# A change to a kernel

A Trainium2 kernel in raw Bass. Each change is traced through the code before it is run; then its result is given, and at the end why.

## The inputs

From the reference program:

~~~python
kernel_name = 'mk_decoder_preln_d1_seqx_r8_c8e0a4'
~~~

The reference program's inputs, by name, type and shape:

~~~text
x: float32 [32, 128, 128]
ctx_768: float32 [32, 128, 96]
L0_attn_Wh: float32 [128, 128]
L0_attn_bh: float32 [128]
L0_attn_Wq: float32 [128, 128]
L0_attn_bq: float32 [128]
L0_attn_Wk: float32 [128, 128]
L0_attn_bk: float32 [128]
L0_attn_Wv: float32 [128, 128]
L0_attn_bv: float32 [128]
L0_attn_beta: float32 [128]
L0_attn_ln_w: float32 [128]
L0_attn_ln_b: float32 [128]
L0_attn_Wo: float32 [128, 128]
L0_attn_bo: float32 [128]
L0_xattn_Wq: float32 [128, 1024]
L0_xattn_Wk: float32 [96, 1024]
L0_xattn_Wv: float32 [96, 1024]
L0_xattn_Wo: float32 [1024, 128]
L0_xattn_bo: float32 [128]
L0_ffn_gate_w: float32 [128, 8]
L0_ffn_sh_gate: float32 [128, 256]
L0_ffn_sh_up: float32 [128, 256]
L0_ffn_sh_down: float32 [256, 128]
L0_ffn_rt_gate: float32 [8, 128, 256]
L0_ffn_rt_up: float32 [8, 128, 256]
L0_ffn_rt_down: float32 [8, 256, 128]
~~~

## The kernel

This version passes the check below. Parts that the changes do not touch are left out, as marked.

~~~python
import itertools
from contextlib import ExitStack
import concourse.bass as bass
from concourse import mybir
F32 = mybir.dt.float32
F32R = mybir.dt.float32r
BF16 = mybir.dt.bfloat16
I32 = mybir.dt.int32
ALU = mybir.AluOpType
ACT = mybir.ActivationFunctionType
AX = mybir.AxisListType
P = 128
class Ring:
    def __init__(self, banks, ready, emptied):
        self.banks, self.ready, self.emptied = banks, ready, emptied
# ... lines 16 to 24 left out
    def made(self, name):
        return self.ready, self.index[name] + 1
# ... lines 27 to 37 left out
def decoder_layer(nc, x, ctx_in, Wh, bh, Wq, bq, Wk, bk, Wv, bv, beta, ln_w, ln_b, Wo, bo,
                  XWq, XWk, XWv, XWo, Xbo, gate_w, sh_gate, sh_up, sh_down, rt_gate, rt_up, rt_down,
                  r_scratch, routed, out):
    B, S, D = x.shape
    DE = ctx_in.shape[2]
    INNER = XWq.shape[1]
    DH = 64
    XH = INNER // DH
    AH = 16
    E, _, I = rt_gate.shape
    GB = 4
    NG = B // GB
    NC = 4
    NK = INNER // P
# ... lines 52 to 54 left out
    ROW = 2 * D + 1
# ... lines 56 to 62 left out
    with ctx:
# ... lines 64 to 76 left out
        b_hkv = sb("b_hkv", [P, 3 * D])
        beta_bc = sb("beta_bc", [P, D])
# ... lines 79 to 82 left out
        xwq_hi = sb("xwq_hi", [P, INNER], F32R)
        xwq_lo = sb("xwq_lo", [P, INNER], F32R)
        xwk_hi = sb("xwk_hi", [DE, INNER], F32R)
        xwk_lo = sb("xwk_lo", [DE, INNER], F32R)
        xwv_hi = sb("xwv_hi", [DE, INNER], F32R)
        xwv_lo = sb("xwv_lo", [DE, INNER], F32R)
# ... lines 89 to 106 left out
        x1 = sb("x1", [P, GB, D])
        stats = sb("stats", [P, 3, GB, 6])
        mv = sb("mv", [P, 3, GB, 2])
        var_eps = sb("var_eps", [P, 3, GB])
        rstd = sb("rstd", [P, 3, GB])
        qT = sb("qT", [P, 2, NK, 2 * S])
        kT = sb("kT", [P, 2, NK, 2 * S])
# ... lines 114 to 120 left out
        gate = sb("gate", [P, E])
# ... lines 122 to 124 left out
        before = sb("before", [P, P], BF16)
# ... lines 126 to 141 left out
        score = sb("score", [P, 2, GB])
        act3 = sb("act3", [P, I // P, GB * S])
        rank = sb("rank", [P, GB, E])
        row_f = sb("row_f", [P, GB])
        row_i = sb("row_i", [P, 2, GB], I32)
        record = sb("record", [P, 2, GB, ROW])
# ... lines 148 to 156 left out
        part = sb("part", [1, E, E])
        tiles_to = sb("tiles_to", [1, E])
        taken = sb("taken", [1, E + 1])
        first = sb("first", [1, E + 1])
# ... lines 161 to 168 left out
        x1n = xn
        x1n_first, gT_first = h3, h3T
        gT = qsT
        raw = x2[:].rearrange("p a b n -> p (a b n)")
        rawkvh, rawq1, rawgu = raw[:, 0:3 * D], raw[:, 3 * D:4 * D], raw[:, 4 * D:4 * D + 2 * I]
        rawq = prob[:, 0, 0:INNER]
        rawk = prob[0:DE, 0, INNER:2 * INNER]
        rawv = prob[0:DE, 1, 0:INNER]
# ... lines 177 to 191 left out
        wb_in = sem("bias_rows_landed")
# ... lines 193 to 205 left out
        w_hi = sem("cross_weights_high_part")
        w_lo = sem("cross_weights_low_part")
# ... lines 208 to 246 left out
        at_ready = sem("activation_turned")
        at_copied = sem("activation_turned_copied")
        dn_ready = sem("down_ready")
        y_done = sem("y_done")
        r1 = Ring(bank[2:6], sem("r1_made"), {"act": sem("r1_emptied_act"), "dve": sem("r1_emptied_dve")})
# ... lines 252 to 258 stand in the diff
        def unit_of_group(g):
            return g + 1 if g else 0
        def units_up_to(g):
            return g + 2
        def whole(u):
            return u >= 2
        PE_S1 = {(0, 2): "turn x", (0, 3): "project first pair", (1, 0): "project second pair",
                 (1, 1): "project q", (1, 2): "k^T v", (1, 3): "q k^T v", (2, 2): "turn gated",
                 (2, 0): "turn context", (2, 3): "output", (3, 2): "turn x1"}
        ACT_S1 = {(0, 2): "copy x^T", (1, 1): "sigmoids", (2, 2): "copy gated^T",
                  (2, 0): "context high", (3, 2): "x1^T high"}
        DVE_S1 = {(0, 0): "stats of x", (0, 1): "x normalised", (0, 2): "x^T low", (0, 3): "first pair", (1, 0): "second pair", (1, 2): "mask",
                  (1, 3): "attention", (2, 0): "gating, first half", (2, 1): "gating, second half",
# ... lines 272 to 288 stand in the diff
        PE_TAIL = {4: ["turn h"], 5: ["logits"], 6: ["gate and up 0"], 7: ["rank"], 8: ["gate and up 1"],
                   10: ["down"]}
        ACT_TAIL = {4: ["copy h^T"], 6: ["score", "tanh 0"], 8: ["tanh 1"]}
        DVE_TAIL = {3: ["normalise"], 4: ["h^T low"], 6: ["route", "activate 0"], 7: ["rows"], 8: ["activate 1"], 10: ["shared"]}
        POOL_TAIL = {2: ["rstd"], 7: ["record"], 10: ["scatter 0"], 11: ["scatter 1"], 12: ["scatter 2"],
                     13: ["scatter 3"]}
        TABLE_STEPS = (8, 9, 11)
        END_STEPS = range(9, 9 + E)
        S1_BANKS = {"turn x": [(0, "dve")], "project first pair": [(1, "dve"), (2, "dve")],
                    "project second pair": [(3, "dve"), (4, "dve")], "project q": [(5, "act")],
                    "k^T v": [(6, "dve"), (7, "dve")], "q k^T v": [(8, "dve"), (9, "dve")],
                    "turn gated": [(10, "act")], "output": [(11, "dve")], "turn context": [(13, "dve")],
                    "turn x1": [(12, "dve")]}
        def s1_banks(u, step):
            if whole(u):
                return S1_BANKS[step]
            if step == "project second pair" or (u, step) == (1, "turn context"):
                return []
            return S1_BANKS[step][:1] if step in ("k^T v", "q k^T v") else S1_BANKS[step]
        F_BANKS = {"turn h": [("h", "dve")], "logits": [("l", "dve")],
                   "gate and up 0": [("g0", "dve"), ("u0", "dve")], "rank": [("k", "dve")],
                   "gate and up 1": [("g1", "dve"), ("u1", "dve")], "down": [("d", "dve")]}
        def qk_of(n, b):
            if n == -4:
                return [("k", 0, b)]
            part = "k" if n % 2 else "q"
# ... lines 315 to 321 stand in the diff
            return 0 <= m < B
        for n in range(FIRST, LAST + 1):
            for b in range(NC):
                if live(n):
                    r1.add(("T", n, b), "act")
# ... lines 327 to 335 left out
                for unit, step in steps_at(PE_S1, S1_AT, n, b):
                    for u, engine in s1_banks(unit, step):
                        r2.add((("s1", unit), u), engine)
# ... lines 339 to 341 left out
        for step in itertools.chain.from_iterable(PE_TAIL.values()):
            for u, engine in F_BANKS[step]:
                r2.add((NG - 1, u), engine)
# ... lines 345 to 348 left out
        gu_bank = [r1.bank(("T", B - 1, NC - 1)), r1.bank(("PV", B - 1, 0))]
# ... lines 350 to 352 left out
        def _(sp):
            def load_x(g):
                sp.dma_start(xin[:, g % 2], x[GB * g:GB * g + GB].rearrange("b s d -> s b d"))\
                    .then_inc(x_in[g % 2], 16)
            def load_ctx(g):
                sp.dma_start(ctx_nat[:], ctx_in[GB * g:GB * g + GB].rearrange("b s d -> s b d"))\
                    .then_inc(c_in, 16)
            bc = lambda v: v.partition_broadcast(P)
            def load_first(half):
                two = slice(2 * half, 2 * half + 2)
# ... lines 363 to 375 stand in the diff
            sp.dma_start(rawv, XWv).then_inc(wx_in[2], 16)
            load_x(1)
            sp.dma_start(xwo[:], XWo.rearrange("(j p) n -> p j n", p=P)).then_inc(xwo_in, 16)
            sp.dma_start(gate[:], gate_w).then_inc(wm_in, 16)
            sp.dma_start(rawgu[:, 0:I], sh_gate).then_inc(wm_in, 16)
            sp.dma_start(rawgu[:, I:], sh_up).then_inc(wm_in, 16)
            sp.dma_start(sh_dn[:], sh_down.rearrange("(k p) n -> p k n", p=P)).then_inc(wm_in, 16)
            sp.wait_ge(consts, CONSTS)
            sp.dma_start(routed[E * REGION:E * REGION + P, :], blank[:]).then_inc(blank_in, 16)
            for g in range(1, NG):
                sp.wait_ge(*r2.made((("s1", unit_of_group(g - 1)), 13)))
                load_ctx(g)
                if g + 1 < NG:
                    sp.wait_ge(x1_in, units_up_to(g - 1))
                    load_x(g + 1)
            sp.wait_ge(s_ready, 4 * B)
            gu_v = rt_gu.rearrange("p (e c) -> p e c", e=E)
            sp.dma_start(gu_v[:, :, 0:I], rt_gate.rearrange("e h i -> h e i")).then_inc(wr_in, 16)
            sp.dma_start(gu_v[:, :, I:], rt_up.rearrange("e h i -> h e i")).then_inc(wr_in, 16)
            sp.dma_start(rt_dn.rearrange("p (k n) -> p k n", n=D),
                         rt_down.rearrange("e (k p) n -> p (e k) n", p=P)).then_inc(wr_in, 16)
            def load_tile(j):
                if j >= RING:
                    sp.wait_ge(out_in[j % RING], 16 * (j // RING))
                half, i = (0, j) if j < ROUND1 else (1, j - ROUND1)
                first_row = sp.value_load(row_tab[0:1, half, i:i + 1], min_val=0, max_val=E * REGION)
                sp.dma_start(rec[:, j % RING, :], routed[bass.ds(first_row, P), :]).then_inc(rec_in[j % RING], 16)
            sp.wait_ge(*r1.made(("T", B - 2, NC - 1)))
            sp.wait_ge(table, TABLE_1)
            sp.wait_ge(routed_in[0], 16 * GB * (NG // 2))
            sp.wait_ge(routed_in[1], 16 * GB * (NG // 2 - 1))
            for j in range(ROUND1):
                if j == EVEN:
                    sp.wait_ge(*r1.made(("T", B - 1, NC - 1)))
                load_tile(j)
            sp.wait_ge(blank_in, 16 * (E + 1))
            sp.wait_ge(routed_in[1], 16 * GB * (NG // 2))
            sp.wait_ge(table, TABLE_2)
# ... lines 414 to 416 left out
        def _(pool):
            def rstd_of(k, u):
                pool.wait_ge(stat_in[k], u + 1)
                of = slice(*UNITS[u][1:])
                nc.gpsimd.tensor_tensor(rstd[:, k, of], var_eps[:, k, of], neg_half[:, of], ALU.pow)\
                    .then_inc(rstd_in[k], 1)
            def normalise(dst, src, k, c, u):
                pool.wait_ge(rstd_in[k], u + 1)
                nc.gpsimd.tensor_tensor(dst, src, spread(mv[:, k, :, 0], 2, D), ALU.subtract).then_inc(centred[c], 1)
                pool.wait_ge(centred[c], u - 1)
                nc.gpsimd.tensor_tensor(dst, dst, spread(rstd[:, k], 2, D), ALU.mult).then_inc(normed[k], 1)
            def s1(u, step):
                g, b0, b1 = UNITS[u]
                of = slice(b0, b1)
                if step == "rstd of x":
                    rstd_of(0, u)
# ... lines 433 to 439 stand in the diff
                    nc.gpsimd.tensor_tensor(hb[:, of], hkv[:, of, 0:D], spread(lnb_bc[:], 1, b1 - b0), ALU.mult)\
                        .then_inc(gate_in, 1)
                if step == "rstd of attention":
                    rstd_of(1, u)
                if step == "rstd of x1":
                    rstd_of(2, u)
                if step == "residual":
                    pool.wait_ge(x1_in, u + 1)
                    nc.gpsimd.tensor_tensor(x1b[:, g % 2, of], x1[:, of], spread(xbo_bc[:], 1, b1 - b0), ALU.add)\
                        .then_inc(x1b_in, 1)
            def ffn(g, step):
                if step == "rstd":
                    pool.wait_ge(x2_in, g + 1)
                    nc.gpsimd.tensor_tensor(rstd3[:], var3[:], neg_half[:], ALU.pow).then_inc(rstd3_in, 1)
                if step == "record":
# ... lines 455 to 457 left out
                    nc.gpsimd.tensor_tensor(record[:, g % 2, :, 0:D], h3[:], spread(score[:, 1], 2, D), ALU.mult)\
                        .then_inc(rec_h, 1)
                    nc.gpsimd.iota(record[:, g % 2, :, 2 * D].bitcast(I32), [[S, GB]], base=GB * S * g,
                                   channel_multiplier=1).then_inc(rec_t, 1)
                if step.startswith("scatter"):
# ... lines 463 to 466 left out
                    for b in range(GB) if step == "scatter" else (int(step[-1]),):
                        pool.indirect_dma_start(
                            routed, bass.IndirectOffsetOnAxis(ap=row_i[:, g % 2, b:b + 1], axis=0),
                            record[:, g % 2, b, :], None).then_inc(routed_in[g % 2], 16)
            def norm_probs(m, c):
                pool.wait_ge(rec_done, 2 * m + c // 2 + 1)
                cols = slice(c * NC * S, (c + 1) * NC * S)
                view = prob[:, m % 2, cols].rearrange("p (h k) -> p h k", k=S)
                nc.gpsimd.tensor_tensor(view, view, spread(rden[:, m % 2, c * NC:(c + 1) * NC], 2, S), ALU.mult)\
# ... lines 476 to 484 left out
            for d in range(D // AH):
                pool.wait_ge(consts, CONSTS_FIRST + 2 + d)
                nc.gpsimd.affine_select(out=hm, in_=hm, compare_op=ALU.not_equal, fill=1.0, base=-AH * d,
                                        pattern=[[0, KVW // AH], [-1, AH]], channel_multiplier=1)\
                    .then_inc(consts, 1)
# ... lines 490 to 509 stand in the diff
            nc.gpsimd.iota(tile_off[:], [[P, ROUND1]], base=0, **ramp).then_inc(consts, 1)
            nc.gpsimd.memset(taken[:], 0.0).then_inc(consts, 1)
            nc.gpsimd.memset(upto[:], 1.0).then_inc(consts, 1)
# ... lines 513 to 519 stand in the diff
                        norm_probs(n, 2)
                        norm_probs(n, 3)
                    if b == 2 and live(n + 1):
# ... lines 523 to 529 stand in the diff
            def write_out(j):
                pool.wait_ge(y_done, j + 1)
                pool.indirect_dma_start(
                    out.rearrange("b s d -> (b s) d"),
                    bass.IndirectOffsetOnAxis(ap=rec[:, j % RING, 2 * D:].bitcast(I32), axis=0),
                    yo[:, j % RING, :], None, bounds_check=TOKENS - 1, oob_is_err=False)\
                    .then_inc(out_in[j % RING], 16)
            for j in range(TILES + 3):
                if 0 <= j - 3 < TILES:
                    write_out(j - 3)
                for step in POOL_TAIL.get(j, ()):
                    ffn(NG - 1, step)
# ... lines 542 to 544 left out
        def _(dve):
# ... lines 546 to 550 left out
            def stats_of(k, src, b0, b1):
                for b in range(b0, b1):
                    last = nc.vector.bn_stats(stats[:, k, b, :], src[:, b, :])
                link(last)
                for b in range(b0, b1):
                    last = nc.vector.bn_aggr(mv[:, k, b, :], stats[:, k, b, :])
                link(last)
                nc.vector.tensor_scalar(var_eps[:, k, b0:b1], mv[:, k, b0:b1, 1], EPS, None, ALU.add)\
                    .then_inc(stat_in[k], 1)
            def normalise_first(dst, src, k, u):
                dve.wait_ge(rstd_in[k], u + 1)
                for b in range(*UNITS[u][1:]):
                    last = nc.vector.tensor_scalar(dst[:, b, :], src[:, b, :], mv[:, k, b, 0:1], rstd[:, k, b:b + 1],
                                                   ALU.subtract, ALU.mult)
                last.then_inc(normed[k], 1)
            def made(ring, name):
                dve.wait_ge(*ring.made(name))
                return ring.bank(name)
            def s1(u, step):
                g, b0, b1 = UNITS[u]
                of, cols = slice(b0, b1), slice(b0 * S, b1 * S)
# ... lines 572 to 580 left out
                if step == "x^T low":
                    ps = made(r2, (name, 0))
                    dve.wait_ge(xT_hi, u + 1)
                    nc.vector.tensor_tensor(xnT_lo[:, cols], ps[:, cols], xnT_hi[:, cols].bitcast(F32), ALU.subtract)\
                        .then_inc(r2.emptied["dve"], 1)
                if step == "first pair" or (step == "second pair" and whole(u)):
                    for i in ((1, 2) if step == "first pair" else (3, 4)):
# ... lines 588 to 590 left out
                        nc.vector.tensor_tensor(hkv[:, b0 + i - 1, 0:3 * D], ps[:, 0:3 * D], b_hkv[:], ALU.add)\
                            .then_inc(r2.emptied["dve"], 1)
                if step == "mask":
                    for i in range((b1 - b0) // 2):
# ... lines 595 to 598 left out
                        last.then_inc(r2.emptied["dve"], 1)
                if step == "attention":
                    for i in range((b1 - b0) // 2):
# ... lines 602 to 610 left out
                        last.then_inc(r2.emptied["dve"], 1)
                    dve.wait_ge(*r2.freed((name, 9 if whole(u) else 8)))
# ... lines 613 to 628 left out
                if step == "x1":
# ... lines 630 to 635 left out
                    nc.vector.tensor_tensor(x1[:, of], t[:, of], spread(bo_bc[:], 1, b1 - b0), ALU.add)\
                        .then_inc(r2.emptied["dve"], 1)
# ... lines 638 to 644 left out
                if step == "context low" and u != 1:
                    ps = made(r2, (name, 13))
                    dve.wait_ge(hi_in[0], g + 1)
                    nc.vector.tensor_tensor(ctxT_lo[:, g % 2], ps[0:DE, :], ctxT_hi[:, g % 2].bitcast(F32),
                                            ALU.subtract).then_inc(r2.emptied["dve"], 1)
                if step == "x1^T low":
                    ps = made(r2, (name, 12))
                    dve.wait_ge(hi_in[1], u + 1)
                    nc.vector.tensor_tensor(xn2T_lo[:, g % 2, cols], ps[:, cols], xn2T_hi[:, g % 2, cols].bitcast(F32),
                                            ALU.subtract).then_inc(r2.emptied["dve"], 1)
            def ffn(g, step):
# ... lines 656 to 661 left out
                if step == "h^T low":
                    ps = made(r2, (g, "h"))
                    dve.wait_ge(h3_hi, g + 1)
                    nc.vector.tensor_tensor(h3T_lo[:], ps[:], h3T_hi[:].bitcast(F32), ALU.subtract)\
                        .then_inc(r2.emptied["dve"], 1)
                if step == "route":
# ... lines 668 to 671 left out
                    nc.vector.tensor_tensor(found[:], lg, spread(top[:], 2, E), ALU.is_equal)\
                        .then_inc(r2.emptied["dve"], 1)
# ... lines 674 to 678 left out
                if step in ("activate 0", "activate 1"):
# ... lines 680 to 682 left out
                    nc.vector.scalar_tensor_tensor(out=act3[:, k, :], in0=act3[:, k, :], scalar=1.0, in1=gps[:],
                                                   op0=ALU.add, op1=ALU.mult).then_inc(r2.emptied["dve"], 1)
                    ups = made(r2, (g, f"u{k}"))
                    dve.wait_ge(*r2.freed((g, f"g{k}")))
                    nc.vector.scalar_tensor_tensor(out=act3[:, k, :], in0=act3[:, k, :], scalar=0.5, in1=ups[:],
                                                   op0=ALU.mult, op1=ALU.mult).then_inc(r2.emptied["dve"], 1)
                if step == "rows":
                    dve.wait_ge(score_t, g + 1)
                    nc.vector.tensor_scalar(score[:, 1, :], score[:, 0, :], 0.5, 0.5, ALU.mult, ALU.add)\
                        .then_inc(score_in, 1)
                    ps = made(r2, (g, "k"))
                    link(nc.vector.tensor_tensor(rank[:], ps[:, 0:GB * E].rearrange("p (b e) -> p b e", e=E),
                                                 spread(next_row[:], 1, GB), ALU.add))
                    nc.vector.tensor_tensor(next_row[:], ps[:, GB * E:GB * E + E], next_row[:], ALU.add)\
                        .then_inc(r2.emptied["dve"], 1)
                    link(nc.vector.tensor_tensor(rank[:], rank[:], onehot[:], ALU.mult))
                    link(nc.vector.tensor_reduce(row_f[:], rank[:], AX.X, ALU.add))
# ... lines 700 to 702 left out
                if step == "shared":
                    ps = made(r2, (g, "d"))
                    if g >= 2:
                        dve.wait_ge(routed_in[g % 2], 16 * GB * (g // 2))
                    nc.vector.tensor_tensor(record[:, g % 2, :, D:2 * D], ps[:].rearrange("p (b n) -> p b n", n=D),
                                            x2[:, g % 2], ALU.add).then_inc(r2.emptied["dve"], 1)
                    dve.wait_ge(*r2.freed((g, "d")))
                    dve.sem_inc(rec_x, 1)
            def row_max(m, c):
                dve.wait_ge(s_ready, NC * m + c + 1)
                nc.vector.tensor_reduce(mneg[:, m % 2, c * NC:(c + 1) * NC],
                                        bank[c % 2][:].rearrange("p (h k) -> p h k", k=S), AX.X, ALU.max,
                                        negate=True).then_inc(max_done, 1)
            def reciprocal(m, j):
                dve.wait_ge(exp_done, NC * m + 2 * j + 2)
# ... lines 718 to 727 stand in the diff
                    .then_inc(r1.emptied["dve"], 1)
            def residual(m):
                g, b = m // GB, m % GB
                ps = made(r1, ("out", m))
                dve.wait_ge(x1b_in, unit_of_pair(m // 2) + 1)
                nc.vector.tensor_tensor(x2[:, g % 2, b, :], ps[:, 0:D], x1b[:, g % 2, b, :], ALU.add)\
                    .then_inc(r1.emptied["dve"], 1)
# ... lines 735 to 744 left out
            def count_tiles(tiles, compare):
                entry(nc.vector.tensor_tensor(over[:], spread(cnt[:], 2, TOKENS // P), steps[:], compare))
                entry(nc.vector.tensor_reduce(ntiles[:], over[:], AX.X, ALU.add))
                entry(nc.vector.tensor_tensor(part[:], spread(ntiles[:], 1, E), upto[:], ALU.mult))
                entry(nc.vector.tensor_reduce(tiles_to[:], part[:], AX.X, ALU.add))
                nc.vector.scalar_tensor_tensor(out=ntiles[:], in0=ntiles[:], scalar=-float(P), in1=stride[:],
                                               op0=ALU.mult, op1=ALU.add)
                entry(nc.vector.tensor_tensor(passed[:, 0:tiles, :], spread(tiles_to[:], 1, tiles),
                                              tile_no[:, 0:tiles, :], ALU.is_le))
            def fill_table(half, tiles):
                entry(nc.vector.tensor_reduce(t_expert[:, 0:tiles], passed[:, 0:tiles, :], AX.X, ALU.add))
                nc.vector.tensor_scalar(exp_tab[:, half, 0:tiles], t_expert[:, 0:tiles], float(E - 1), None, ALU.min)
                entry(nc.vector.tensor_tensor(skipped[:, 0:tiles, :], passed[:, 0:tiles, :],
                                              spread(ntiles[:], 1, tiles), ALU.mult))
                entry(nc.vector.tensor_reduce(t_row[:, 0:tiles], skipped[:, 0:tiles, :], AX.X, ALU.add))
                entry(nc.vector.scalar_tensor_tensor(out=t_row[:, 0:tiles], in0=t_row[:, 0:tiles],
                                                     scalar=first[:, 0:1], in1=tile_off[:, 0:tiles], op0=ALU.add,
# ... lines 762 to 764 left out
            def first_table():
                nc.vector.tensor_copy(first[:, 0:E], region[:])
                nc.vector.memset(first[:, E:], float(E * REGION))
                nc.vector.memset(stride[:], float(REGION))
                entry(nc.vector.scalar_tensor_tensor(out=cnt[:], in0=next_row[0:1, :], scalar=-float(P),
                                                     in1=region[:], op0=ALU.add, op1=ALU.subtract))
# ... lines 771 to 773 left out
                entry(nc.vector.tensor_tensor(cnt[:], taken[:, 1:], taken[:, 0:E], ALU.subtract))
                entry(nc.vector.scalar_tensor_tensor(out=first[:, 0:E], in0=cnt[:], scalar=float(P), in1=region[:],
                                                     op0=ALU.mult, op1=ALU.add))
                entry(nc.vector.tensor_tensor(stride[:], first[:, 1:], first[:, 0:E], ALU.subtract))
                assert entries[0] == TABLE_1
            def second_table(third):
                if third == 0:
                    entry(nc.vector.tensor_copy(tail_i[:], next_row[0:1, :]))
                    assert entries[0] == TAILS
                    entry(nc.vector.tensor_tensor(cnt[:], next_row[0:1, :], first[:, 0:E], ALU.subtract))
# ... lines 784 to 788 left out
            for n in range(FIRST, B):
                for b in range(NC):
# ... lines 791 to 796 left out
                        row_max(n + 1, b + 1)
                    if b % 2 and live(n + 1):
                        empty_v(n + 1, b // 2)
                    for piece in qk_of(n, b):
                        if qk_engine(*piece) == "dve":
# ... lines 802 to 824 stand in the diff
                        s1(u, step)
                        if u == 0 and step == "x normalised":
                            dve.wait_ge(w1_hi, 1)
                            nc.vector.tensor_tensor(wkvh_lo[:], rawkvh, wkvh_hi[:].bitcast(F32), ALU.subtract)
                            nc.vector.tensor_tensor(wq_lo[:], rawq1, wq_hi[:].bitcast(F32), ALU.subtract)\
                                .then_inc(w1_lo, 1)
                    for g, step in steps_at(DVE_F, F_AT, n, b):
                        if g == 0 and step == "route":
                            dve.wait_ge(consts, CONSTS)
                        ffn(g, step)
                    if (n, b) == (B - 2, 3):
                        dve.wait_ge(*r2.freed((NG - 2, "k")))
                        first_table()
            def activate(j):
# ... lines 839 to 842 left out
                nc.vector.scalar_tensor_tensor(out=act4[:, j % 2], in0=tanh4[:, j % 2], scalar=1.0, in1=ps[:, 0:I],
                                               op0=ALU.add, op1=ALU.mult).then_inc(act_half, 1)
                dve.wait_ge(act_half, j + 1)
                nc.vector.scalar_tensor_tensor(out=act4[:, j % 2], in0=act4[:, j % 2], scalar=0.5,
                                               in1=ps[:, I:2 * I], op0=ALU.mult, op1=ALU.mult)\
# ... lines 848 to 854 left out
            for j in range(TILES + 3):
                if 0 <= j - 1 < TILES:
                    activate(j - 1)
                if 0 <= j - 3 < TILES:
                    finish(j - 3)
                if j == 2:
                    residual(B - 1)
                for step in DVE_TAIL.get(j, ()):
                    ffn(NG - 1, step)
                if j in TABLE_STEPS:
                    if j == TABLE_STEPS[0]:
                        dve.wait_ge(*r2.freed((NG - 1, "k")))
                    second_table(TABLE_STEPS.index(j))
        @block.scalar
        def _(act):
            def made(ring, name):
                act.wait_ge(*ring.made(name))
                return ring.bank(name)
            def s1(u, step):
                g, b0, b1 = UNITS[u]
                of, cols = slice(b0, b1), slice(b0 * S, b1 * S)
                name = ("s1", u)
                if step == "copy x^T":
                    nc.scalar.copy(xnT_hi[:, cols], made(r2, (name, 0))[:, cols]).then_inc(xT_hi, 1)
                if step == "sigmoids":
                    ps = made(r2, (name, 5))
                    if u == 0:
                        act.wait_ge(bq_in, 16)
                    nc.scalar.activation(qsT[:, cols], ps[:, cols], ACT.Sigmoid, bias=bq_col[:])\
                        .then_inc(r2.emptied["act"], 1)
# ... lines 885 to 891 stand in the diff
                    nc.scalar.copy(xn2T_hi[:, g % 2, cols], made(r2, (name, 12))[:, cols]).then_inc(hi_in[1], 1)
            def ffn(g, step):
                if step == "copy h^T":
                    nc.scalar.copy(h3T_hi[:], made(r2, (g, "h"))[:])
                    nc.scalar.copy(h3T[:], r2.bank((g, "h"))[:]).then_inc(h3_hi, 1)
                if step == "score":
                    act.wait_ge(top_in, g + 1)
                    nc.scalar.activation(score[:, 0, :], top[:], ACT.Tanh, scale=0.5).then_inc(score_t, 1)
                if step in ("tanh 0", "tanh 1"):
                    k = int(step[-1])
                    ps = made(r2, (g, f"g{k}"))
                    nc.scalar.activation(act3[:, k, :], ps[:], ACT.Tanh, scale=0.5).then_inc(tanh_in, 1)
            def exp_chunk(m, c):
                act.wait_ge(max_done, NC * m + c + 1)
                for i in range(NC):
                    p = c * NC + i
# ... lines 908 to 910 left out
                last.then_inc(exp_done, 1)
            def empty_T(m, c):
                nc.scalar.copy(probT[:, m % 2, c * 512:(c + 1) * 512], made(r1, ("T", m, c))[:])\
                    .then_inc(r1.emptied["act"], 1)
            def empty_PV(m, j):
# ... lines 916 to 925 stand in the diff
                tail = act.value_load(tail_i[0:1, e:e + 1], min_val=e * REGION, max_val=e * REGION + TOKENS)
                act.dma_start(routed[bass.ds(tail, P), :], blank[:]).then_inc(blank_in, 16)
            bc = lambda v: v.partition_broadcast(P)
# ... lines 929 to 938 stand in the diff
            for n in range(FIRST, B):
                for b in range(NC):
                    if (n, b) == (-1, 2):
                        act.wait_ge(wm_in, 16 * 4)
                        nc.scalar.copy(sh_gu_hi[:], rawgu).then_inc(wm_hi, 1)
# ... lines 944 to 952 left out
                        empty_PV(n - 1, 1)
                    for u, step in steps_at(ACT_S1, S1_AT, n, b):
                        s1(u, step)
                    if (n, b) == (FIRST, 3):
                        act.wait_ge(wx_in[0], 16)
# ... lines 958 to 964 stand in the diff
                    for g, step in steps_at(ACT_F, F_AT, n, b):
                        ffn(g, step)
            for j in range(TILES + 3):
                if j < TILES:
                    act.wait_ge(ft_ready, j + 1)
                    nc.scalar.copy(recT[:, j % 2], bank[0][:, 0:P]).then_inc(ft_copied, 1)
# ... lines 971 to 976 left out
                if 0 <= j - 2 < TILES:
# ... lines 978 to 980 left out
                    nc.scalar.copy(act4T[:, j % 2], at_bank[j % 2][:, 0:I]).then_inc(at_copied, 1)
                if j < 2:
                    empty_PV(B - 1, j)
                for step in ACT_TAIL.get(j, ()):
                    ffn(NG - 1, step)
# ... lines 986 to 988 left out
        def _(pe):
# ... lines 990 to 998 left out
            def turned(name, src, b0=0, b1=GB, wide=D):
                ps = claim(r2, name)
                for b in range(b0, b1):
                    last = pe.transpose(ps[0:wide, b * S:(b + 1) * S], src[:, b, 0:wide], ident[:])
                last.then_inc(r2.ready, 1)
            def s1(u, step):
                g, b0, b1 = UNITS[u]
                cols = slice(b0 * S, b1 * S)
                name = ("s1", u)
                if step == "turn x":
                    pe.wait_ge(normed[0], u + 1)
                    turned((name, 0), xn, b0, b1)
                if step == "project first pair" or (step == "project second pair" and whole(u)):
                    pe.wait_ge(*r2.freed((name, 0)))
                    for i in ((1, 2) if step == "project first pair" else (3, 4)):
                        ps = claim(r2, (name, i))
                        b = b0 + i - 1
                        product3(ps[:, 0:3 * D], xnT_hi[:, b * S:(b + 1) * S], xnT_lo[:, b * S:(b + 1) * S], wkvh_hi[:],
                                 wkvh_lo[:]).then_inc(r2.ready, 1)
                if step == "project q":
                    product3(claim(r2, (name, 5))[:, cols], wq_hi[:], wq_lo[:], xnT_hi[:, cols], xnT_lo[:, cols])\
                        .then_inc(r2.ready, 1)
                if step == "k^T v":
                    pe.wait_ge(k_sig, u + 1)
                    for i in range((b1 - b0) // 2):
                        ps = claim(r2, (name, 6 + i))
                        for j in range(2):
                            b = b0 + 2 * i + j
# ... lines 1027 to 1029 left out
                if step == "q k^T v":
                    for i in range((b1 - b0) // 2):
                        ps = claim(r2, (name, 8 + i))
                        pe.wait_ge(*r2.freed((name, 6 + i)))
                        for j in range(2):
                            b = b0 + 2 * i + j
                            last = pe.matmul(ps[:, j * KVW:(j + 1) * KVW], qsT[:, b * S:(b + 1) * S], kvm[:, b, :],
                                             start=True, stop=True)
                        last.then_inc(r2.ready, 1)
                if step == "turn gated":
                    pe.wait_ge(normed[1], u + 1)
                    turned((name, 10), attn, b0, b1)
                if step == "output":
                    ps = claim(r2, (name, 11))
# ... lines 1044 to 1050 stand in the diff
                    last.then_inc(r2.ready, 1)
                if step == "turn context" and u != 1:
                    pe.wait_ge(c_in, 16 * (g + 1))
# ... lines 1054 to 1060 stand in the diff
                    turned((g, "h"), h3)
                if step == "logits":
                    ps = claim(r2, (g, "l"))
                    pe.wait_ge(*r2.freed((g, "h")))
                    if g == 0:
                        pe.wait_ge(wm_lo, 1)
                    for b in range(GB):
                        last = pe.matmul(ps[:, b * E:(b + 1) * E], h3T[:, b * S:(b + 1) * S], gate[:],
                                         start=True, stop=True)
                    last.then_inc(r2.ready, 1)
                if step in ("gate and up 0", "gate and up 1"):
# ... lines 1072 to 1075 left out
                if step == "rank":
# ... lines 1077 to 1088 left out
                if step == "down":
# ... lines 1090 to 1096 left out
            def scores(m, j):
                pair, cols = m // 2, slice((m % 2) * S, (m % 2) * S + S)
                if j == 0 and m % 2 == 0:
                    pe.wait_ge(*r1.freed(("q", pair, 2)))
                    pe.wait_ge(*r1.freed(("q", pair, 3)))
                    if m == 0:
                        pe.wait_ge(*r1.freed(("k", pair, 3)))
                if 2 * m + j > 0:
                    pe.wait_ge(exp_done, NC * m + 2 * j)
                for i in range(4):
                    for half in range(2):
                        rows = slice(DH * half, DH * half + DH)
# ... lines 1109 to 1112 left out
            def turn_probs(m, c):
                ps = claim(r1, ("T", m, c))
                pe.wait_ge(norm_done, NC * m + c + 1)
# ... lines 1116 to 1119 left out
            def prob_v(m, j):
                ps = claim(r1, ("PV", m, j))
                pe.wait_ge(*r1.freed(("v", m, j)))
                pe.wait_ge(*r1.freed(("T", m, 2 * j + 1)))
# ... lines 1124 to 1139 left out
            def make_qk(part, pair, i):
                ps = claim(r1, (part, pair, i))
                g = pair // 2
                cols = slice((pair % 2) * 2 * S, (pair % 2) * 2 * S + 2 * S)
                if i == 0:
                    unit, use = (unit_of_pair(pair), 12) if part == "q" else (unit_of_group(g), 13)
                    pe.wait_ge(*r2.freed((("s1", unit), use)))
                    if pair == 0:
                        pe.wait_ge(w_lo, 1 if part == "k" else 2)
                for c in range(2):
                    w = slice((2 * i + c) * P, (2 * i + c + 1) * P)
                    dst = ps[:, c * 2 * S:(c + 1) * 2 * S]
# ... lines 1152 to 1158 left out
            def make_v(m, half):
                ps = claim(r1, ("v", m, half))
                g, b = m // GB, m % GB
                keys, cols = slice(b * S, (b + 1) * S), slice(half * 512, (half + 1) * 512)
                if m == 0:
                    pe.wait_ge(w_lo, 3)
# ... lines 1165 to 1190 left out
            def expert_of(j):
                half, i = (0, j) if j < ROUND1 else (1, j - ROUND1)
# ... lines 1193 to 1263 left out
~~~

## The check

Each version is built for the chip and then run in the instruction-level simulator with its race detector on. The run must end, and the outputs must be finite and agree with the reference within bounds. A version can fail by a data race, a semaphore race, a deadlock, NaN or inf, wrong values, a read of memory that it has not written, or a refusal by the build. The simulator fills memory that was never written with NaN and refuses most reads of bytes that still belong to an earlier tile.

## Change 1, to the kernel above

~~~diff
--- before.py
+++ after.py
@@ -252,7 +252,8 @@
         r2 = Ring(bank[6:8], sem("r2_made"), {"act": sem("r2_emptied_act"), "dve": sem("r2_emptied_dve")})
         FIRST, LAST = -6, B
         UNITS = [(0, 0, 2), (0, 2, GB)] + [(g, 0, GB) for g in range(1, NG)]
-        S1_AT = [NC * FIRST, NC * FIRST + 11] + [NC * (GB * g - 6) for g in range(1, NG)]
+        FRONT = NC * FIRST
+        S1_AT = [FRONT, FRONT, -NC] + [NC * (GB * g - 6) for g in range(2, NG)]
         F_AT = [NC * (GB * g + GB) for g in range(NG - 1)]
         def unit_of_pair(pair):
             return pair if pair < 2 else pair // 2 + 1
@@ -272,17 +273,26 @@
                   (2, 1.5): "context low", (2, 3): "x1", (3, 0): "x1 normalised", (3, 2): "x1^T low"}
         POOL_S1 = {(0, 0): "rstd of x", (0, 1): "normalise x", (1, 1): "gate terms",
                    (1, 3): "rstd of attention", (2, 3): "rstd of x1", (3, 0): "normalise x1",
-                   (3, 1): "residual"}
+                   (3, 3): "residual"}
         PE_F = {(1, 3): "turn h", (2, 0): "logits", (2, 1): "gate and up 0", (2, 2): "rank",
-                (4, 1): "gate and up 1", (5, 0): "down"}
-        ACT_F = {(1, 3): "copy h^T", (2, 0): "score", (2, 1): "tanh 0", (4, 1): "tanh 1"}
+                (5, 0): "gate and up 1", (5, 1): "down"}
+        ACT_F = {(1, 3): "copy h^T", (2, 0): "score", (2, 1): "tanh 0", (5, 0): "tanh 1"}
         DVE_F = {(1, 1): "normalise", (1, 3): "h^T low", (2, 0): "route", (2, 1): "activate 0", (2, 2): "rows",
-                 (4, 1): "activate 1", (5, 0): "shared"}
-        POOL_F = {(0, 3): "rstd", (2, 3): "record", (5, 1): "scatter"}
+                 (5, 0): "activate 1", (5, 1): "shared"}
+        POOL_F = {(0, 3): "rstd", (2, 3): "record", (5, 2): "scatter"}
         L6 = F_AT[-1]
-        MOVED = {(NG - 2, "gate and up 1"): L6 + 10, (NG - 2, "tanh 1"): L6 + 10, (NG - 2, "activate 1"): L6 + 10,
-                 (NG - 2, "down"): L6 + 11, (NG - 2, "shared"): L6 + 11, (NG - 2, "scatter"): L6 + 11,
-                 (0, "turn context"): S1_AT[0] + 4, (0, "context high"): S1_AT[0] + 4, (0, "context low"): S1_AT[0] + 5}
+        LATE = {NG - 2: {4: ("normalise",), 5: ("turn h", "copy h^T", "h^T low"), 6: ("logits", "score", "route"),
+                         7: ("gate and up 0", "tanh 0", "activate 0", "rank", "rows"),
+                         8: ("gate and up 1", "tanh 1", "activate 1", "record"), 9: ("down", "shared", "scatter")}}
+        HALF = {0: ("stats of x",), 4: ("x normalised", "turn x", "copy x^T", "x^T low", "project first pair", "first pair"),
+                5: ("project q", "sigmoids"), 8: ("k^T v", "mask"), 9: ("q k^T v",), 10: ("attention",),
+                11: ("gating, first half",), 12: ("gating, second half",),
+                13: ("turn gated", "copy gated^T", "output"), 14: ("x1",), 16: ("x1 normalised",),
+                20: ("turn x1", "x1^T high", "x1^T low")}
+        MOVED = {(NG - 2, step): L6 + beat for beat, steps_ in LATE[NG - 2].items() for step in steps_}
+        MOVED.update({(1, step): FRONT + beat for beat, steps_ in HALF.items() for step in steps_})
+        MOVED.update({(0, "turn context"): FRONT + 4, (0, "context high"): FRONT + 4, (0, "context low"): FRONT + 5,
+                      (2, "turn context"): 0, (2, "context high"): 0, (2, "context low"): 1})
         def steps_at(table_, starts, n, b):
             return [(u, step) for u, a in enumerate(starts) for (slot, beat), step in table_.items()
                     if MOVED.get((u, step), a + NC * slot + int(beat)) == NC * n + b]
@@ -315,7 +325,7 @@
             pair = (n + 3) // 2 if n % 2 else (n + 2) // 2
             if not (part == "k") <= pair < B // 2:
                 return []
-            return [(part, pair, i) for i in (((), (), (0, 1), (2, 3))[b] if n == 0 else (b,))]
+            return [(part, pair, i) for i in (range(4 * (b // 3)) if n == 2 else (b,))]
         def qk_engine(part, pair, i):
             return "act" if i % 2 or (part, pair) == ("k", 0) else "dve"
         def live(m):
@@ -363,13 +373,15 @@
                 sp.dma_start(xin[:, 0, two], x[two].rearrange("b s d -> s b d")).then_inc(x0_in[half], 16)
             load_first(0)
             sp.dma_start(rawq1, Wq).then_inc(w_in, 16)
+            sp.dma_start(b_hkv[:, 0:D], bc(bh)).then_inc(wb_in, 16)
+            sp.dma_start(beta_bc[:], bc(beta)).then_inc(wb_in, 16)
             sp.dma_start(bq_col[:], bq.rearrange("(p o) -> p o", o=1)).then_inc(bq_in, 16)
+            load_first(1)
             sp.dma_start(rawk, XWk).then_inc(wx_in[0], 16)
             load_ctx(0)
             sp.dma_start(lnw_bc[:], bc(ln_w)).then_inc(wl_in, 16)
             sp.dma_start(lnb_bc[:], bc(ln_b)).then_inc(wl_in, 16)
             sp.dma_start(wo[:], Wo).then_inc(wo_in, 16)
-            load_first(1)
             sp.dma_start(rawq, XWq).then_inc(wx_in[1], 16)
             sp.dma_start(bo_bc[:], bc(bo)).then_inc(wl_in, 16)
             sp.dma_start(xbo_bc[:], bc(Xbo)).then_inc(wl_in, 16)
@@ -433,7 +445,7 @@
                 if step == "normalise x" and whole(u):
                     normalise(xn[:], xin[:, g % 2], 0, 0, u)
                 if step == "normalise x1" and whole(u):
-                    normalise(x1n[:], x1[:], 2, 1, u)
+                    normalise(x1n_first[:] if u == 2 else x1n[:], x1[:], 2, 1, u)
                 if step == "gate terms":
                     pool.wait_ge(*r2.freed((("s1", u), 4 if whole(u) else 2)))
                     nc.gpsimd.tensor_tensor(hw[:, of], hkv[:, of, 0:D], spread(lnw_bc[:], 1, b1 - b0), ALU.mult)
@@ -490,20 +502,33 @@
             s1(0, "rstd of x")
             pool.wait_ge(wb_in, 16 * 4)
             nc.gpsimd.tensor_tensor(b_hkv[:, 0:D], b_hkv[:, 0:D], beta_bc[:], ALU.add).then_inc(consts, 1)
+            s1(1, "rstd of x")
+            pool.wait_ge(w_hi, 1)
+            nc.gpsimd.tensor_tensor(xwk_lo[:], rawk, xwk_hi[:].bitcast(F32), ALU.subtract).then_inc(w_lo, 1)
             pool.wait_ge(wl_in, 16 * 4)
             s1(0, "gate terms")
+            s1(1, "gate terms")
+            pool.wait_ge(w_hi, 2)
+            nc.gpsimd.tensor_tensor(xwq_lo[:], rawq, xwq_hi[:].bitcast(F32), ALU.subtract).then_inc(w_lo, 1)
             nc.gpsimd.memset(before[:], 1.0).then_inc(consts, 1)
             pool.wait_ge(consts, CONSTS_S1 + 1)
             nc.gpsimd.affine_select(out=before[:], in_=before[:], compare_op=ALU.is_gt, fill=0.0, base=0,
                                     pattern=[[1, P]], channel_multiplier=-1).then_inc(consts, 1)
             nc.gpsimd.memset(ones16[:], 1.0).then_inc(consts, 1)
             ramp = dict(channel_multiplier=0, allow_small_or_imprecise_dtypes=True)
+            s1(0, "rstd of attention")
+            s1(1, "rstd of attention")
             nc.gpsimd.iota(expert_m[:], [[0, GB], [1, E]], base=-E, **ramp).then_inc(consts, 1)
             nc.gpsimd.iota(next_row[:], [[REGION, E]], base=0, **ramp).then_inc(consts, 1)
             nc.gpsimd.memset(blank[:, 0:2 * D], 0.0).then_inc(consts, 1)
             nc.gpsimd.iota(blank[:, 2 * D:].bitcast(I32), [[0, 1]], base=TOKENS, channel_multiplier=1)\
                 .then_inc(consts, 1)
-            s1(0, "rstd of attention")
+            s1(0, "rstd of x1")
+            s1(0, "residual")
+            pool.wait_ge(w_hi, 3)
+            nc.gpsimd.tensor_tensor(xwv_lo[:], rawv, xwv_hi[:].bitcast(F32), ALU.subtract).then_inc(w_lo, 1)
+            s1(1, "rstd of x1")
+            s1(1, "residual")
             nc.gpsimd.iota(region[:], [[REGION, E]], base=0, **ramp).then_inc(consts, 1)
             nc.gpsimd.iota(steps[:], [[0, E], [P, TOKENS // P]], base=0, **ramp).then_inc(consts, 1)
             nc.gpsimd.iota(tile_no[:], [[1, ROUND1], [0, E]], base=0, **ramp).then_inc(consts, 1)
@@ -513,7 +538,6 @@
             pool.wait_ge(consts, CONSTS - 1)
             nc.gpsimd.affine_select(out=upto[:], in_=upto[:], compare_op=ALU.is_ge, fill=0.0, base=0,
                                     pattern=[[1, E], [-1, E]], channel_multiplier=0).then_inc(consts, 1)
-            EARLY = ("rstd of x", "gate terms", "rstd of attention")
             for n in range(FIRST, B):
                 for b in range(NC):
                     if b == 0 and live(n):
@@ -523,7 +547,7 @@
                         norm_probs(n + 1, 0)
                         norm_probs(n + 1, 1)
                     for u, step in steps_at(POOL_S1, S1_AT, n, b):
-                        if u > 0 or step not in EARLY:
+                        if whole(u):
                             s1(u, step)
                     for g, step in steps_at(POOL_F, F_AT, n, b):
                         ffn(g, step)
@@ -718,10 +742,13 @@
                 cols = slice(8 * j, 8 * j + 8)
                 nc.vector.reciprocal(rden[:, m % 2, cols], den[:, m % 2, cols]).then_inc(rec_done, 1)
             def empty_qk(part, pair, i):
-                ps = made(r1, (part, pair, i))
-                dst = qT if part == "q" else kT
-                nc.vector.tensor_copy(dst[:, pair % 2, 2 * i:2 * i + 2, :],
-                                      ps[:].rearrange("p (k n) -> p k n", k=2)).then_inc(r1.emptied["dve"], 1)
+                src = made(r1, (part, pair, i))[:].rearrange("p (k n) -> p k n", k=2)
+                of = slice(2 * i, 2 * i + 2)
+                if part == "q":
+                    last = nc.vector.tensor_scalar(qT[:, pair % 2, of, :], src, DH ** -0.5, None, ALU.mult)
+                else:
+                    last = nc.vector.tensor_copy(kT[:, pair % 2, of, :], src)
+                last.then_inc(r1.emptied["dve"], 1)
             def empty_v(m, half):
                 ps = made(r1, ("v", m, half))
                 nc.vector.tensor_copy(V[:, m % 2, half * 512:(half + 1) * 512], ps[:])\
@@ -802,23 +829,10 @@
                             empty_qk(*piece)
                     if b == 2 and live(n - 1):
                         residual(n - 1)
-                    if (n, b) == (FIRST + 1, 1):
-                        dve.wait_ge(w_hi, 1)
-                        nc.vector.tensor_tensor(xwk_lo[:], rawk, xwk_hi[:].bitcast(F32), ALU.subtract)\
-                            .then_inc(w_lo, 1)
-                    if (n, b) == (FIRST + 2, 2):
-                        dve.wait_ge(w_hi, 2)
-                        nc.vector.scalar_tensor_tensor(out=xwq_lo[:], in0=rawq, scalar=DH ** -0.5,
-                                                       in1=xwq_hi[:].bitcast(F32), op0=ALU.mult,
-                                                       op1=ALU.subtract).then_inc(w_lo, 1)
                     if (n, b) == (-1, 3):
                         dve.wait_ge(wm_hi, 1)
                         nc.vector.tensor_tensor(sh_gu_lo[:], rawgu, sh_gu_hi[:].bitcast(F32), ALU.subtract)\
                             .then_inc(wm_lo, 1)
-                    if (n, b) == (FIRST + 4, 1):
-                        dve.wait_ge(w_hi, 3)
-                        nc.vector.tensor_tensor(xwv_lo[:], rawv, xwv_hi[:].bitcast(F32), ALU.subtract)\
-                            .then_inc(w_lo, 1)
                     for u, step in steps_at(DVE_S1, S1_AT, n, b):
                         if u == 0 and step == "first pair":
                             dve.wait_ge(consts, CONSTS_S1)
@@ -885,7 +899,7 @@
                     act.wait_ge(*r2.freed((name, 4 if whole(u) else 2)))
                     nc.scalar.activation(hkv[:, of, D:2 * D], hkv[:, of, D:2 * D], ACT.Sigmoid).then_inc(k_sig, 1)
                 if step == "copy gated^T":
-                    nc.scalar.copy((gT if whole(u) else gT_first)[:, cols], made(r2, (name, 10))[:, cols]).then_inc(r2.emptied["act"], 1)
+                    nc.scalar.copy((gT_first if u <= 2 else gT)[:, cols], made(r2, (name, 10))[:, cols]).then_inc(r2.emptied["act"], 1)
                 if step == "context high" and u != 1:
                     nc.scalar.copy(ctxT_hi[:, g % 2], made(r2, (name, 13))[0:DE, :]).then_inc(hi_in[0], 1)
                 if step == "x1^T high":
@@ -916,10 +930,13 @@
                 nc.scalar.copy(oT[:, m % 2, j * 512:(j + 1) * 512], made(r1, ("PV", m, j))[:])\
                     .then_inc(r1.emptied["act"], 1)
             def empty_qk(part, pair, i):
-                ps = made(r1, (part, pair, i))
-                dst = qT if part == "q" else kT
-                nc.scalar.copy(dst[:, pair % 2, 2 * i:2 * i + 2, :],
-                               ps[:].rearrange("p (k n) -> p k n", k=2)).then_inc(r1.emptied["act"], 1)
+                src = made(r1, (part, pair, i))[:].rearrange("p (k n) -> p k n", k=2)
+                of = slice(2 * i, 2 * i + 2)
+                if part == "q":
+                    last = nc.scalar.mul(qT[:, pair % 2, of, :], src, DH ** -0.5)
+                else:
+                    last = nc.scalar.copy(kT[:, pair % 2, of, :], src)
+                last.then_inc(r1.emptied["act"], 1)
             def end_region(e):
                 if e == 0:
                     act.wait_ge(table, TAILS)
@@ -929,10 +946,8 @@
             act.dma_start(rawkvh[:, 0:D], Wh).then_inc(w_in, 16)
             act.dma_start(rawkvh[:, D:2 * D], Wk).then_inc(w_in, 16)
             act.dma_start(rawkvh[:, 2 * D:], Wv).then_inc(w_in, 16)
-            act.dma_start(b_hkv[:, 0:D], bc(bh)).then_inc(wb_in, 16)
             act.dma_start(b_hkv[:, D:2 * D], bc(bk)).then_inc(wb_in, 16)
             act.dma_start(b_hkv[:, 2 * D:], bc(bv)).then_inc(wb_in, 16)
-            act.dma_start(beta_bc[:], bc(beta)).then_inc(wb_in, 16)
             act.wait_ge(w_in, 16 * 4)
             nc.scalar.copy(wkvh_hi[:], rawkvh)
             nc.scalar.copy(wq_hi[:], rawq1).then_inc(w1_hi, 1)
@@ -958,7 +973,7 @@
                         nc.scalar.copy(xwk_hi[:], rawk).then_inc(w_hi, 1)
                     if (n, b) == (FIRST + 1, 2):
                         act.wait_ge(wx_in[1], 16)
-                        nc.scalar.mul(xwq_hi[:], rawq, DH ** -0.5).then_inc(w_hi, 1)
+                        nc.scalar.copy(xwq_hi[:], rawq).then_inc(w_hi, 1)
                     if (n, b) == (FIRST + 2, 3):
                         act.wait_ge(wx_in[2], 16)
                         nc.scalar.copy(xwv_hi[:], rawv).then_inc(w_hi, 1)
@@ -1044,7 +1059,7 @@
                     pe.wait_ge(*r2.freed((name, 10)))
                     if u == 0:
                         pe.wait_ge(wo_in, 16)
-                    t = gT if whole(u) else gT_first
+                    t = gT_first if u <= 2 else gT
                     for b in range(b0, b1):
                         last = pe.matmul(ps[:, b * D:(b + 1) * D], t[:, b * S:(b + 1) * S], wo[:],
                                          start=True, stop=True)
@@ -1054,7 +1069,7 @@
                     turned((name, 13), ctx_nat, wide=DE)
                 if step == "turn x1":
                     pe.wait_ge(normed[2], u + 1)
-                    turned((name, 12), x1n if whole(u) else x1n_first, b0, b1)
+                    turned((name, 12), x1n_first if u <= 2 else x1n, b0, b1)
             def ffn(g, step):
                 if step == "turn h":
                     pe.wait_ge(h3_in, g + 1)
~~~

### Trace

1. The diff, hunk by hunk.
- S1_AT: units 0 and 1 both start at FRONT = -24, unit 2 at -4, the rest at 4·(4g-6).
- Tables: POOL "residual" goes to (3,3). "gate and up 1", "down" and "scatter" go later. New LATE and HALF feed MOVED; unit 2's context steps go to beats 0 and 1. This sets the r2 order (bank[6:8]).
- qk_of: n=2 puts all four pieces at b=3, n=0 goes one per beat (r1, bank[2:6]).
- SP: two bias rows move here from ACT (wb_in); load_first(1) is earlier.
- POOL: unit 2's x1 normalises into x1n_first (h3). The preamble gains the unit 0 and 1 steps and the three weight low parts (w_hi, w_lo); the loop runs only whole units.
- DVE and ACT empty_qk: q is scaled by DH**-0.5 on the way to qT. The DVE low-part blocks go; xwq_hi becomes a plain copy.
- ACT and PE: gT_first and x1n_first are used for u <= 2.

2. Scaling. Before, xwq_hi and xwq_lo both carried DH**-0.5. Now neither does, and both empty_qk versions multiply q once. The scalar is 0.125, a power of two. PSUM reads on DVE and ACT with SBUF outputs are legal. The `tensor_scalar` with second scalar None has the form already used for var_eps. This closes.

3. Low parts on POOL. Operands are rawk/rawq/rawv (aliases of prob) and xw*_hi, all SBUF, so POOL may read them. w_lo is still raised in the order k, q, v, and make_qk waits `1 if part == "k" else 2`. Does an exp overwrite rawq or rawk in prob[:,0] first? exp_chunk(0) waits for max_done, which follows scores(0), which waits for freed q and k pieces, which follow w_lo 2. That closes for q and k. For rawv in prob[:,1], make_v(0) waits for w_lo 3, but the PE loop order is left out.

4. Bias rows. wb_in still gets four increments of 16, two per queue, and POOL waits for 16*4, the full sum. Closed.

5. h3 and h3T for unit 2. Gated^T is copied at -4+10 = 6, and x1 is normalised at 8 and turned at 10. ffn(0) writes h3 at 16+5 = 21. Unit 3 writes xn at 8+1 = 9, which explains the move to h3. No overlap in beats.

6. x1b. Unit 3's residual (g=2) is at 8+15 = 23 and writes x1b[:,0]. The last DVE reader, residual(3), is at n=4, b=2, beat 18; x1 of unit 3 is at 19, and POOL waits for x1_in >= u+1. The order holds if x1_in is raised with or after x1; that line is left out.

7. q pair 2. qk_of(2,3) gives range(4), beat 11. Unit 2's x1^T low is at -4+14 = 10. Pair 2's k is at n=1, beats 4 to 7, after context low at beat 1. The data is there. Whether four r1 claims in a row can all be met depends on left-out lines.

8. Now r2 in the front. Its adds follow PE's program: `for unit, step in steps_at(PE_S1, S1_AT, n, b)`, with units in ascending order. In the first beats the s1 uses are:
- beat 2 (-22): (u0,0), dve
- beat 3 (-21): (u0,1), (u0,2), dve
- beat 4 (-20): unit 0 first. "project second pair" gives []; "turn context" is MOVED to FRONT+4 and gives (u0,13), dve. Then unit 1 by HALF[4]: "turn x" gives (u1,0), and "project first pair" gives (u1,1), (u1,2), all dve.

Made counts: u0's first three are 1..3, (u0,13) is 4, (u1,0) is 5, (u1,1) is 6, (u1,2) is 7. All are dve, so the dve-emptied counts are the same numbers.

9. Does DVE empty in that order? Its beats: x^T low of u0 at 2, first pair of u0 at 3, for a total of 3. At beat 4 DVE_S1 for unit 0 has only "second pair", which does nothing when not whole. "context low" of unit 0 is at `FRONT + 5`. Unit 1 at beat 4 has, in dict order, "x normalised", "x^T low", "first pair". So DVE empties (u1,0), (u1,1), (u1,2) and only afterwards (u0,13). The order is inverted. Before the change unit 1 started at FRONT+11, so nothing of it lay between beats 4 and 5.

10. Does the inversion block? PE turns the context (made 4), then x of unit 1 after normed[0] >= 2 (made 5). For "project first pair" of unit 1 it executes `pe.wait_ge(*r2.freed((name, 0)))`. The body of freed is left out. r2 has one dve semaphore raised by one per emptied use, and the engine is given at add time, so the target for (u1,0) is its place among dve uses: 5.
DVE at beat 4 runs x^T low of u1: made 5 is met, and xT_hi >= 2 comes from ACT's "copy x^T", also at beat 4. It raises the count from 3 to 4. Then "first pair" of u1 waits for r2_made >= 6.
PE holds at dve-emptied 4 < 5 and never makes 6. DVE holds at made 5 < 6 and never reaches beat 5, where "context low" would supply the fifth increment.

11. Could another source help? ACT's context high raises hi_in[0], not r2's dve counter. POOL raises no r2 counter. Nothing of (F, g) runs before beat 16. Any other dve entries added ahead would shift both numbers equally. Could PE project before the wait? No, the wait precedes both the claim and product3. The cycle is closed: PE on DVE's fifth, DVE on PE's sixth.

12. Is the same shape present for unit 2? "turn context" is at 0, after "project second pair" of unit 2 in dict order. DVE does second pair at 0 and context low at 1, and the next dve use is the mask at 2. That order agrees. Only the front is inverted.

13. Could a race come first? The increment from x^T low of u1 makes count 4, which is also the target for (u0,13). It would let PE reuse the context's bank before context low has read it. PE, however, must first pass the wait for 5 and stops there, so no overwrite occurs before the stall.

14. Ranking: the PE/DVE cycle at beat FRONT+4 is met on every schedule, before attention or any output. The r1 burst at n=2 and the alias questions come later and are only possible. The forecast is a deadlock. Its main uncertainty is the unseen body of freed.

Verdict before the run: it deadlocks (chance of passing: 8 in 100).

### Result

The version deadlocked.

~~~text
DeadlockException: Deadlock detected!
simulate(): machine quiescent with 19 timeline(s) still parked — deadlock:
  core 0 I-1557: parked on SemWait { wait: SyncWait { sync_type: semaphore, id: 202, ant_name: Some("r2_made"), wait_mode: sem_ge_imm, wait_value: Some(6), wait_reg: None }, receive_overhead_ns: 7 }
  core 0 I-3897: parked on SemWait { wait: SyncWait { sync_type: semaphore, id: 202, ant_name: Some("r2_made"), wait_mode: sem_ge_imm, wait_value: Some(8), wait_reg: None }, receive_overhead_ns: 4 }
  core 0 I-5678: parked on SemWait { wait: SyncWait { sync_type: semaphore, id: 204, ant_name: Some("r2_emptied_dve"), wait_mode: sem_ge_imm, wait_value: Some(5), wait_reg: None }, receive_overhead_ns: 12 }
  core 0 I-741: parked on SemWait { wait: SyncWait { sync_type: semaphore, id: 204, ant_name: Some("r2_emptied_dve"), wait_mode: sem_ge_imm, wait_value: Some(7), wait_reg: None }, receive_overhead_ns: 35 }
  core 0 I-74: parked on SemWait { wait: SyncWait { sync_type: semaphore, id: 116, ant_name: Some("constants_ready"), wait_mode: sem_ge_imm, wait_value: Some(28), wait_reg: None }, receive_overhead_ns: 0 }
[cut]
~~~

## Trying a fix

Steps 9 to 11 found it: PE is parked on r2_emptied_dve 5, DVE on r2_made 6. "context low" must precede unit 1's empties. The same inversion recurs at beat FRONT+14, where DVE takes unit 0's "x1^T low" before unit 1's "x1", made earlier.

~~~diff
--- before.py
+++ after.py
@@ -288,9 +288,9 @@
                 5: ("project q", "sigmoids"), 8: ("k^T v", "mask"), 9: ("q k^T v",), 10: ("attention",),
                 11: ("gating, first half",), 12: ("gating, second half",),
-                13: ("turn gated", "copy gated^T", "output"), 14: ("x1",), 16: ("x1 normalised",),
+                13: ("turn gated", "copy gated^T", "output", "x1"), 16: ("x1 normalised",),
                 20: ("turn x1", "x1^T high", "x1^T low")}
         MOVED = {(NG - 2, step): L6 + beat for beat, steps_ in LATE[NG - 2].items() for step in steps_}
         MOVED.update({(1, step): FRONT + beat for beat, steps_ in HALF.items() for step in steps_})
-        MOVED.update({(0, "turn context"): FRONT + 4, (0, "context high"): FRONT + 4, (0, "context low"): FRONT + 5,
+        MOVED.update({(0, "turn context"): FRONT + 4, (0, "context high"): FRONT + 4, (0, "context low"): FRONT + 4,
                       (2, "turn context"): 0, (2, "context high"): 0, (2, "context low"): 1})
         def steps_at(table_, starts, n, b):
~~~

At FRONT+4 unit 0 precedes unit 1 on PE, ACT and DVE, so the context's low part supplies dve count 4 and unit 1's "x^T low" count 5. At FRONT+13 "x1" follows "output", ahead of unit 0's "x1^T low" at 14. No new wait points backwards and no count changes. The risk is a fault hidden behind the deadlock: four q claims at n = 2, or buffer reuse in left-out lines. Chance of passing: 73 in 100.

The patched version passed the check.

The pass bears out the patch as a whole, in the simulator and not on a chip. It cures the deadlock by making DVE's order agree with PE's, and no fill order, wait or count is changed. What it gives up is one beat of slack before "context low" and before unit 1's "x1", each now in the beat of its producer. The "x1" hunk was not tested alone. The printed lines show the inversion there but no cycle: DVE can empty unit 0's "x1^T low" first, and its increment then stands for unit 1's "x1". Whether that alone would fail depends on left-out lines.

## Why change 1 failed

The rule comes from the code: r2 keeps one counter per emptying engine, with targets in the order in which PE fills, so each engine has to empty in that order. Before the change unit 1 started at `FRONT + 11`, so its first steps came after unit 0's "context low", and its "x1" fell at `FRONT + 22`, after unit 0's "x1^T low" at `FRONT + 14`.

Engines synchronise only through semaphores, as the Trainium skill's overview states, so a chip would hang too.

The trace in hindsight. The trace's forecast was right; steps 9 and 10 decided it. Step 12 is incomplete: it compares unit 2 and ends "Only the front is inverted", without tracing unit 1's "output" at 13 and "x1" at 14 against unit 0's "turn x1" and "x1^T low" at 14. That is a second inversion, which the patched version removes and which was never run alone. Step 10 rested on the unseen body of `freed`; the printed target 5 settles that. Steps 3, 6 and 7 left doubts on unseen lines about rawv, x1_in and the r1 burst; the pass of the patched version finds no fault there in the simulator.

To carry over. When units of a shared ring are rescheduled to overlap, write out per beat the order in which the producer fills and each emptying engine empties. A count-based target stands for its own use only where the two orders agree for that engine, so compare them at every overlap and not just the first.
